# GNN layer: edge-message sums, grouped attention, feed-forward products and layer normalisation

A Trainium2 kernel in raw Bass, and a series of changes to it. Each change is traced through the code, then its result is given.

The kernel runs one schedule of 264 turns, and the Sync, Scalar, Vector and Tensor engines each walk it in their own instruction streams. In a turn the Tensor engine forms edge products in `EA`, the Scalar engine turns them into `msg` by a Relu, and every group of 1024 edges is summed through a one-hot product into `G`, copied to `agg`, transposed back into `G` and added by the Vector engine into `aggT`. Between these steps, attention over groups of 32 nodes runs slab by slab (512 nodes) through the single PSUM bank `XA`, with stages `q`, `k`, `sc`, `soft`, `v` and `av`. Node blocks then pass through `w1`, `B`, `z`, `m1`, `m2`, `T`, `log` and `y`. Counting semaphores order everything across engines, most waits being computed from a slab, block, group or product index.

## The inputs

The reference program's inputs, by name, type and shape:

~~~text
x: float32 [8192, 256]
src: int32 [131072]
dst: int32 [131072]
edge_attr_64: float32 [131072, 64]
L0_gnn_w_e: float32 [64, 256]
L0_gnn_b_e: float32 [256]
L0_gnn_w1: float32 [256, 256]
L0_gnn_b1: float32 [256]
L0_gnn_w2: float32 [256, 256]
L0_gnn_b2: float32 [256]
L0_gnn_bn1_g: float32 [256]
L0_gnn_bn1_b: float32 [256]
L0_gnn_in_w: float32 [768, 256]
L0_gnn_in_b: float32 [768]
L0_gnn_out_w: float32 [256, 256]
L0_gnn_out_b: float32 [256]
L0_gnn_bn2_g: float32 [256]
L0_gnn_bn2_b: float32 [256]
L0_gnn_m_w1: float32 [256, 512]
L0_gnn_m_b1: float32 [512]
L0_gnn_m_w2: float32 [512, 256]
L0_gnn_m_b2: float32 [256]
L0_gnn_bn3_g: float32 [256]
L0_gnn_bn3_b: float32 [256]
~~~

## The kernel

This version passes the check below. Parts that the changes do not touch are left out, as marked.

~~~python
from contextlib import ExitStack
import concourse.bass as bass
from concourse import mybir
fp32 = mybir.dt.float32
i32 = mybir.dt.int32
ALU = mybir.AluOpType
ACT = mybir.ActivationFunctionType
AX = mybir.AxisListType
N, C, E, ED = 8192, 256, 131072, 64
H, NPG = 4, 32
DH = C // H
CC = C // 128
P = 128
TG = 8
GE = TG * P
NG = E // GE
PG = TG // 2
NP = NG * PG
IT = 32
GI = NG // IT
TI = GI * PG // 2
ND = NP // 2
NB = N // IT
NX = 8
NM = 8
NEA = 3
AHEAD = 3
SLACK = 1
BN_SCALE = 1.0 / (1.0 + 1e-5) ** 0.5
LN_EPS = 1e-5
PER = N // NG
SUB = 2
TS = TG // SUB
W = P // SUB
FULL = 512
NJ = N // FULL
RB = FULL // P
V_INB, V_B1, V_B2, V_G1, V_A1, V_OB, V_G2, V_A2, V_MB1, V_MB2, V_G3, V_A3 = (
    0, 6, 8, 10, 12, 14, 16, 18, 20, 24, 26, 28)
NV = 30
NXT, NOT = 3, 2
SCALE_TURN, FOLD_TURN, BIAS_TURN = 9, 11, 12
HEADS = {"q": (0, 1), "k": (2, 3), "sc": (4, 6), "soft": (5, 7), "v": (8, 9), "av": (11, 13)}
HEADS_EARLY = {"q": (0, 1), "k": (2, 3), "sc": (4, 5), "soft": (5, 6), "v": (7, 8), "av": (9, 10)}
def heads_base(J):
    return max(16 * J - 12, 12 * J)
BLOCKS = [(FULL * J, FULL) for J in range(12)] + [
    (6144 + 256 * n, 256) for n in range(6)] + [(7680 + 128 * n, 128) for n in range(4)]
NODES = {"w1": (0, 1), "B": (3, 5), "z": (4, 6), "m1": (7, 8, 9, 10), "m2": (11, 13),
         "T": (14, 15), "log": (15, 16), "y": (16, 17), "xn": (8, 9), "out": (17, 18)}
NODES_256 = {"w1": (0,), "B": (1,), "z": (2,), "m1": (2, 3), "m2": (4,), "T": (5,), "log": (6,),
             "y": (7,), "xn": (2,), "out": (8,)}
FIRST_256 = {12: 213, 13: 219, 14: 225, 15: 231, 16: 237, 17: 245}
NODES_128 = {
    18: {"w1": (249,), "B": (250,), "z": (251,), "m1": (251,), "m2": (252,), "T": (253,),
         "log": (254,), "y": (255,), "xn": (249,), "out": (256,)},
    19: {"w1": (252,), "B": (253,), "z": (254,), "m1": (254,), "m2": (255,), "T": (256,),
         "log": (257,), "y": (258,), "xn": (), "out": (259,)},
    20: {"w1": (256,), "B": (257,), "z": (258,), "m1": (258,), "m2": (259,), "T": (260,),
         "log": (261,), "y": (262,), "xn": (254,), "out": (263,)},
    21: {"w1": (257,), "B": (258,), "z": (259,), "m1": (259,), "m2": (260,), "T": (261,),
         "log": (261,), "y": (262,), "xn": (), "out": (263,)},
}
LASTB = 21
SUMS = {(2 * n + 3 if n < NG - 4 else 2 * n + 2): n for n in range(NG)}
TURNS = 264
CHUNKS = {"w1": CC, "B": CC, "m1": 2 * CC, "m2": CC}
def uses(b, stage):
    w = BLOCKS[b][1]
    if stage == "T":
        return max(1, w // 256)
    return max(1, CHUNKS[stage] * w // FULL)
def before(b, stage):
    return sum(uses(n, stage) for n in range(b))
def chunks(b, stage, use):
    w = BLOCKS[b][1]
    per = CHUNKS[stage] // uses(b, stage)
    return [(per * use + n, slice(n * w, (n + 1) * w)) for n in range(per)]
def nodes_in(turn, stages):
    found = []
    for b in range(len(BLOCKS)):
        if b < 12:
            plan, base = NODES, 16 * b + 21
        elif b < 18:
            plan, base = NODES_256, FIRST_256[b]
        else:
            plan, base = NODES_128[b], 0
        found += [(b, s, n) for s in stages for n, at in enumerate(plan[s]) if base + at == turn]
    return found
def heads_in(turn, stages):
    found = []
    for J in range(NJ):
        plan = HEADS_EARLY if J < 3 else HEADS
        found += [(J, s, n) for s in stages for n, at in enumerate(plan[s])
                  if heads_base(J) + at == turn]
    return found
def covering(first, last):
    return max(b for b, (n0, w) in enumerate(BLOCKS) if n0 < last and n0 + w > first)
def stores_before(unit):
    return sum(2 if 256 * u >= 7680 else 1 for u in range(unit % 2, unit, 2))
class Kept:
    pass
def gnn_layer(nc, t, out):
    k = Kept()
    k.t, k.out = t, out
    k.sum_dram = nc.dram_tensor("sum_dram", (N, C), fp32, kind="Internal").ap()
    k.oT_dram = nc.dram_tensor("oT_dram", (IT, P, CC, NB), fp32, kind="Internal").ap()
    with ExitStack() as ctx:
        def sb(name, shape, dt=fp32):
            return ctx.enter_context(nc.sbuf_tensor(name, shape, dt))
        k.bank = [ctx.enter_context(nc.psum_tensor(f"bank{n}", [P, 512], fp32)) for n in range(8)]
        k.EA, k.G = k.bank[0:4], k.bank[4]
        k.X = k.bank[5:8]
        k.XA, k.XN, k.KB = k.X
        k.aggT = sb("aggT", [P, CC, N])
        k.ident, k.iota = sb("ident", [P, P]), sb("iota", [P, W])
        k.even, k.eps = sb("even", [P, 1]), sb("eps", [P, 1])
        k.vecT = sb("vecT", [P, NV])
        k.s12 = sb("s12", [P, 8])
        k.c0, k.c3, k.mb1 = sb("c0", [P, CC]), sb("c3", [P, CC]), sb("mb1", [P, 4])
        k.fold = sb("fold", [P, CC])
        k.base_i, k.bad_i = sb("base_i", [P, SUB, P], i32), sb("bad_i", [P, 1], i32)
        k.lohi = sb("lohi", [P, 6, SUB])
        k.bad = sb("bad", [P, 1])
        k.srcs = sb("srcs", [P, NG * TG], i32)
        k.rel = sb("rel", [P, NG, TG])
        k.we = sb("we", [P, C])
        k.iwT, k.owT = sb("iwT", [P, CC, 3 * C]), sb("owT", [P, CC, C])
        k.w1, k.w2 = sb("w1", [P, CC, C]), sb("w2", [P, CC, C])
        k.m1, k.m2 = sb("m1", [P, CC, 2 * C]), sb("m2", [P, 4, C])
        k.xg = sb("xg", [P, NX, 2 * C])
        k.ea = sb("ea", [P, NEA, 4 * P])
        k.msg = sb("msg", [P, NM, 2 * C])
        k.onehot = sb("onehot", [P, 2, TG, W])
        k.agg = sb("agg", [P, C])
        k.be_rows = k.agg
        k.xT = sb("xT", [P, NXT, CC, FULL])
        k.qT = sb("qT", [P, CC, FULL])
        k.kbd = sb("kbd", [P, CC, FULL // W, 2, W])
        k.vn = k.qT[:, :, :].rearrange("p c (a n) -> p (c a) n", n=C)
        k.dif, k.probT = sb("dif", [P, RB, H, NPG]), sb("probT", [P, 2, 2 * H, P])
        k.ex = k.prob = k.dif
        k.mx, k.sm, k.rs = sb("mx", [P, 2 * H]), sb("sm", [P, 2 * H]), sb("rs", [P, 2 * H])
        k.oT = sb("oT", [P, NOT, CC, FULL])
        k.h1, k.o = sb("h1", [P, CC, FULL]), sb("o", [P, CC, FULL])
        k.z, k.h2 = sb("z", [P, CC, FULL]), sb("h2", [P, 4, FULL])
        k.xn = sb("xn", [P, 2, 2, C])
        k.y = k.xn
        k.dst_g = k.h2[:, 0:2, :].rearrange("p c n -> p (c n)").bitcast(i32)
        k.dst_p = k.oT[:, 0, :, :].rearrange("p c (g t) -> p (c g) t", t=TG).bitcast(i32)
        k.gammas = k.xn[:, :, :, :].rearrange("p a b c -> p (a b) c")[:, 0:3, :]
        k.stats, k.mv = sb("stats", [P, 2, 2, 6]), sb("mv", [P, 2, 2, 2])
        k.logv, k.root = sb("logv", [P, 2, 2]), sb("root", [P, 2, 2])
        k.rstd, k.fix = sb("rstd", [P, 2]), sb("fix", [P, 2])
        program(nc, k)
def program(nc, k):
# ... lines 157 to 159 left out
    with ExitStack() as ctx:
        def sem(name):
            return ctx.enter_context(nc.semaphore(name))
# ... lines 163 to 198 left out
        def cols(b):
            w = BLOCKS[b][1]
            at = 0 if w == FULL else b % 2 * 256
            return slice(at, at + w)
        def part(b):
            n0, w = BLOCKS[b]
            return n0 // FULL, slice(n0 % FULL, n0 % FULL + w)
        def rows(b, use):
            n0, w = BLOCKS[b]
            first = n0 % 256 // P
            return n0 // 256 + use, slice(first, first + min(w, 256) // P)
        def bank(b, stage):
            if b == LASTB:
                return EA[("w1", "B", "m1", "m2", "T").index(stage) % 4]
            return k.XA if b in (18, 20) else k.XN
        @block.sync
        def _(sp):
            def load_ea(n):
                if n >= NEA:
                    sp.wait_ge(s_prod, 2 * (n - NEA) + 2)
                sp.dma_start(ea[:, n % NEA, :], t["ea"][n, :, :]).then_inc(s_ea[n % NEA], 16)
            def load_xT(J):
                if J >= NXT:
                    last = covering((J - NXT) * FULL, (J - NXT + 1) * FULL)
                    sp.wait_ge(s_o, before(last + 1, "B"))
                for two in range(2):
                    sp.dma_start(k.xT[:, J % NXT, :, two * NB:(two + 1) * NB],
                                 t["xT"][2 * J + two, :, :, :]).then_inc(s_xT[J % NXT], 16)
            def preload(i):
                if i >= 2:
                    sp.wait_ge(s_pre[i % 2], 16 * (i // 2))
                sp.dma_start(aggT[:, :, i * NB:(i + 1) * NB],
                             t["xT"][i, :, :, :]).then_inc(s_pre[i % 2], 16)
# ... lines 232 to 240 left out
            for turn in range(TURNS):
# ... lines 242 to 255 left out
                for b, stage, use in nodes_in(turn, ("out", "xn")):
                    unit, sub = rows(b, use)
                    if stage == "out":
                        row = BLOCKS[b][0] + use * 256
                        count = (sub.stop - sub.start) * P
                        sp.wait_ge(s_y, before(b, "T") + use + 1)
                        sp.dma_start(k.out[row:row + count, :].rearrange("(b p) c -> p b c", p=P),
                                     k.y[:, unit % 2, sub, :]).then_inc(s_out[unit % 2], 16)
                    else:
                        if unit < 2:
# ... lines 266 to 270 left out
            def stored():
                for n in range(2):
                    sp.wait_ge(s_out[n], 16 * stores_before(IT + n))
                for n in range(NOT):
                    sp.wait_ge(s_ost[n], 16 * (IT // NOT))
# ... lines 276 to 281 left out
        def _(pool):
            nc.gpsimd.memset(ident[:, :], 0.0).then_inc(s_ident, 1)
            pool.wait_ge(s_ident, 1)
            nc.gpsimd.affine_select(out=ident[:, :], in_=ident[:, :], compare_op=ALU.not_equal,
                                    fill=1.0, base=0, pattern=[[-1, P]],
                                    channel_multiplier=1).then_inc(s_ident, 1)
            nc.gpsimd.iota(k.iota[:, :], [[1, W]], base=0, channel_multiplier=0,
                           allow_small_or_imprecise_dtypes=True).then_inc(s_ident, 1)
            nc.gpsimd.iota(k.even[:, :], [[1, 1]], base=0, channel_multiplier=PER,
                           allow_small_or_imprecise_dtypes=True).then_inc(s_ident, 1)
            for q in range(NP):
                if q == 0:
# ... lines 294 to 309 left out
        def _(act):
            nc.scalar.preload_act_table_set("natural_log_exp_and_others")
            act.dma_start(k.be_rows[:, :], t["be_rows"]).then_inc(s_ber, 16)
            act.dma_start(k.we[:, :], t["we"]).then_inc(s_we, 16)
            act.dma_start(vecT[:, :], t["vec"]).then_inc(s_vec, 16)
            act.dma_start(k.iwT[:, :, :], t["in_w"]).then_inc(s_in, 16)
            act.dma_start(k.gammas[:, :, :], t["gammas"]).then_inc(s_gam, 16)
            act.dma_start(k.owT[:, :, :], t["out_w"]).then_inc(s_ow, 16)
            act.dma_start(k.w1[:, :, :], t["w1"]).then_inc(s_w1, 16)
            act.dma_start(k.w2[:, :, :], t["w2"]).then_inc(s_w2, 16)
            act.dma_start(k.m1[:, :, :], t["m1"]).then_inc(s_m1, 16)
            act.dma_start(k.m2[:, :, :], t["m2"]).then_inc(s_m2, 16)
            def message(q):
                act.wait_ge(s_prod, q // 2 + 1)
                nc.scalar.activation(msg[:, q % NM, :], EA[q % 4][:, :], ACT.Relu
                                     ).then_inc(s_msg, 1)
            def copy_agg(n):
                act.wait_ge(s_seg, n + 1)
                nc.scalar.copy(k.agg[:, :], G[:, 0:C]).then_inc(s_agg, 1)
            def attention(J, stage, n):
                X = k.XA
                if stage == "q":
                    if J == 0 and n == 0:
                        act.wait_ge(s_vec, 16)
                    act.wait_ge(s_qk, 4 * J + n + 1)
                    nc.scalar.activation(k.qT[:, n, :], X[:, :], ACT.Identity,
                                         bias=vecT[:, V_INB + n:V_INB + n + 1]).then_inc(s_qkc, 1)
                if stage == "k":
                    if J == 0 and n == 0:
                        act.wait_ge(s_kbd, 1)
                    act.wait_ge(s_qk, 4 * J + 2 + n + 1)
                    for h in range(2):
                        of = slice(h * DH, (h + 1) * DH)
                        ins = nc.scalar.activation(
                            k.kbd[of, n, :, h, :], X[of, :].rearrange("p (r n) -> p r n", n=W),
                            ACT.Identity, bias=vecT[of, V_INB + 2 + n:V_INB + 3 + n])
                    ins.then_inc(s_qkc, 1)
                if stage == "soft":
                    act.wait_ge(s_dif, 2 * J + n + 1)
                    nc.scalar.activation(k.ex[:, 2 * n:2 * n + 2, :, :],
                                         k.dif[:, 2 * n:2 * n + 2, :, :], ACT.Exp,
                                         scale=DH ** -0.5).then_inc(s_exp, 1)
                if stage == "v":
                    act.wait_ge(s_v, 2 * J + n + 1)
                    nc.scalar.copy(k.vn[:, 2 * n:2 * n + 2, :].rearrange("p b c -> p (b c)"),
                                   X[:, :]).then_inc(s_vc, 1)
                if stage == "av":
                    act.wait_ge(s_av, 2 * J + n + 1)
                    if J >= NOT and n == 0:
                        act.wait_ge(s_ost[J % NOT], 32 * (J // NOT))
                    nc.scalar.copy(k.oT[:, J % NOT, :, n * NB:(n + 1) * NB],
                                   X[:, :].rearrange("p (c n) -> p c n", c=CC)).then_inc(s_oc, 1)
            def node(b, stage, use):
                at = cols(b)
                if stage == "w1":
                    act.wait_ge(s_p1, before(b, "w1") + use + 1)
                    for c, of in chunks(b, "w1", use):
                        ins = nc.scalar.activation(k.h1[:, c, at], bank(b, "w1")[:, of], ACT.Relu,
                                                   bias=vecT[:, V_B1 + c:V_B1 + c + 1])
                    ins.then_inc(s_h1, 1)
                if stage == "z":
                    act.wait_ge(s_o, before(b, "B") + use + 1)
                    if b == 0 and use == 0:
                        act.wait_ge(s_bias, 1)
                    for c, _ in chunks(b, "B", use):
                        ins = nc.scalar.activation(k.z[:, c, at], k.o[:, c, at], ACT.Identity,
                                                   bias=k.c3[:, c:c + 1], scale=s12[:, 4 + c:5 + c])
                    ins.then_inc(s_z, 1)
                if stage == "m1":
                    act.wait_ge(s_p3, before(b, "m1") + use + 1)
                    for c, of in chunks(b, "m1", use):
                        ins = nc.scalar.activation(k.h2[:, c, at], bank(b, "m1")[:, of], ACT.Relu,
                                                   bias=k.mb1[:, c:c + 1])
                    ins.then_inc(s_h2, 1)
                if stage == "log":
                    v = before(b, "T") + use
                    _, sub = rows(b, use)
                    act.wait_ge(s_mv, v + 1)
                    nc.scalar.activation(k.logv[:, v % 2, sub], k.mv[:, v % 2, sub, 1], ACT.Ln,
                                         bias=k.eps[:, 0:1]).then_inc(s_log, 1)
                    act.wait_ge(s_log, v + 1)
                    nc.scalar.activation(k.root[:, v % 2, sub], k.logv[:, v % 2, sub], ACT.Exp,
                                         scale=-0.5).then_inc(s_root, 1)
            for turn in range(TURNS):
                for q in (2 * turn, 2 * turn + 1):
                    if q < NP:
                        message(q)
                if turn in SUMS:
                    copy_agg(SUMS[turn])
                for J, stage, n in heads_in(turn, ("q", "k", "soft", "v", "av")):
                    attention(J, stage, n)
                for b, stage, use in nodes_in(turn, ("z", "w1", "m1", "log")):
                    node(b, stage, use)
            with act.If(act.value_load(k.bad_i[0:1, 0:1], min_val=0, max_val=1) > 0):
                act.wait_ge(s_go, 1)
                general_scalar(nc, k, g, act)
        @block.vector
        def _(dve):
            made, soft = [0], [0]
            def step_of(ins):
                ins.then_inc(s_own, 1)
                made[0] += 1
            def settle():
                dve.wait_ge(s_own, made[0])
            def soft_of(ins):
                ins.then_inc(s_soft, 1)
                soft[0] += 1
            lo, hi, base, bad, span, off = (k.lohi[:, n, :] for n in range(6))
            even = k.even[:, 0:1].to_broadcast([P, SUB])
            X = k.XN
# ... lines 420 to 442 left out
            settle()
            nc.vector.tensor_copy(lo, k.bad[:, 0:1].to_broadcast([P, SUB])).then_inc(s_base, 1)
            dve.wait_ge(s_baseT, 1)
            dve.wait_ge(s_dstp, 16)
# ... lines 447 to 459 left out
            def weights(turn):
                if turn == SCALE_TURN:
                    dve.wait_ge(s_gam, 16)
                    dve.wait_ge(s_ow, 16)
                    dve.wait_ge(s_w2, 16)
                    dve.wait_ge(s_m2, 16)
                    for n, (w, blocks) in enumerate(((k.w2, CC), (k.owT, CC), (k.m2, 4))):
                        ins = nc.vector.scalar_tensor_tensor(
                            w[:, :, :], w[:, :, :], BN_SCALE,
                            k.gammas[:, n:n + 1, :].to_broadcast([P, blocks, C]),
                            ALU.mult, ALU.mult)
                    ins.then_inc(s_scaled, 1)
                    dve.wait_ge(s_vec, 16)
                    for n, v in enumerate((V_G1, V_G2, V_G3)):
                        ins = nc.vector.tensor_scalar(s12[:, 2 * n:2 * n + 2], vecT[:, v:v + 2],
                                                      BN_SCALE, None, ALU.mult)
                    step_of(ins)
                if turn == FOLD_TURN:
                    settle()
                    nc.vector.tensor_tensor(s12[:, 6:8], s12[:, 0:2], s12[:, 2:4], ALU.add)
                    nc.vector.tensor_tensor(k.c0[:, :], s12[:, 0:2], vecT[:, V_B2:V_B2 + 2],
                                            ALU.mult)
                    nc.vector.tensor_tensor(k.fold[:, :], s12[:, 2:4], vecT[:, V_OB:V_OB + 2],
                                            ALU.mult)
                    step_of(nc.vector.tensor_tensor(k.c3[:, :], vecT[:, V_A1:V_A1 + 2],
                                                    vecT[:, V_A2:V_A2 + 2], ALU.add))
                    settle()
                    step_of(nc.vector.tensor_tensor(k.c0[:, :], k.c0[:, :], k.fold[:, :], ALU.add))
                    settle()
                    step_of(nc.vector.tensor_tensor(k.c0[:, :], k.c0[:, :], k.c3[:, :], ALU.add))
                    settle()
                    dve.wait_ge(s_fold, 1)
                    nc.vector.tensor_tensor(k.c0[:, :], k.c0[:, :], X[:, 0:2], ALU.add
                                            ).then_inc(s_c0, 1)
                    dve.wait_ge(s_c0, 1)
                    step_of(nc.vector.tensor_tensor(k.c3[:, :], k.c0[:, :],
                                                    vecT[:, V_MB2:V_MB2 + 2], ALU.add))
                    settle()
                    step_of(nc.vector.tensor_tensor(k.c3[:, :], k.c3[:, :], s12[:, 4:6], ALU.mult))
                    settle()
                    nc.vector.tensor_tensor(k.c3[:, :], k.c3[:, :], vecT[:, V_A3:V_A3 + 2],
                                            ALU.add)
                if turn == BIAS_TURN:
                    dve.wait_ge(s_mc, 1)
                    nc.vector.tensor_tensor(k.mb1[:, :], X[:, 4:8], vecT[:, V_MB1:V_MB1 + 4],
                                            ALU.add).then_inc(s_bias, 1)
# ... lines 506 to 516 left out
            def make_onehot(n):
                if n >= 2:
                    dve.wait_ge(s_seg, n - 1)
                nc.vector.tensor_tensor(
                    onehot[:, n % 2, :, :],
                    KB[:, C:C + W].unsqueeze(1).to_broadcast([P, TG, W]),
                    k.rel[:, n, :].unsqueeze(2).to_broadcast([P, TG, W]),
                    ALU.is_equal).then_inc(s_oh, 1)
            def add_agg(n):
                at = [nc.vector.value_load(k.base_i[0:1, sub, n:n + 1], min_val=0, max_val=N - W)
                      for sub in range(SUB)]
                dve.wait_ge(s_aggT, n + 1)
                if n:
                    dve.wait_ge(s_added, n)
                if n == 0:
                    for m in range(AHEAD - 1):
                        dve.wait_ge(s_pre[m], 16)
                block = n // GI + AHEAD - 1
                if n % GI == 0 and block < IT:
                    dve.wait_ge(s_pre[block % 2], 16 * (block // 2 + 1))
                sums = G[:, 0:C].rearrange("p (c n) -> p c n", n=P)
                for sub in range(SUB):
                    if sub:
                        dve.wait_ge(s_half, n + 1)
                    window = aggT[:, :, bass.ds(at[sub], W)]
                    nc.vector.tensor_tensor(window, sums[:, :, sub * W:(sub + 1) * W], window,
                                            ALU.add).then_inc(s_added if sub else s_half, 1)
            def attention(J, stage, n):
                quarter = [slice(m * NPG, (m + 1) * NPG) for m in range(P // NPG)]
                scores = k.XA[:, :].rearrange("p (a n) -> p a n", n=W)
                dif = k.dif[:, 2 * n:2 * n + 2, :, :].rearrange("p r h n -> p (r h) n")
                if stage == "sc":
                    dve.wait_ge(s_sc, 2 * J + n + 1)
                    for m, g in enumerate(quarter):
                        own = slice(m % 2 * NPG, m % 2 * NPG + NPG)
                        ins = nc.vector.tensor_reduce(k.mx[g, :], scores[g, :, own], AX.X, ALU.max)
                    soft_of(ins)
                    dve.wait_ge(s_soft, soft[0])
                    for m, g in enumerate(quarter):
                        own = slice(m % 2 * NPG, m % 2 * NPG + NPG)
                        ins = nc.vector.tensor_tensor(
                            dif[g, :, :], scores[g, :, own],
                            k.mx[g, :].unsqueeze(2).to_broadcast([NPG, 2 * H, NPG]), ALU.subtract)
                    ins.then_inc(s_dif, 1)
                if stage == "soft":
                    prob = k.prob[:, 2 * n:2 * n + 2, :, :].rearrange("p r h n -> p (r h) n")
                    dve.wait_ge(s_exp, 2 * J + n + 1)
                    soft_of(nc.vector.tensor_reduce(k.sm[:, :], prob, AX.X, ALU.add))
                    dve.wait_ge(s_soft, soft[0])
                    soft_of(nc.vector.reciprocal(k.rs[:, :], k.sm[:, :]))
                    dve.wait_ge(s_soft, soft[0])
                    soft_of(nc.vector.tensor_tensor(
                        prob, prob, k.rs[:, :].unsqueeze(2).to_broadcast([P, 2 * H, NPG]),
                        ALU.mult))
                    dve.wait_ge(s_soft, soft[0])
                    for g in quarter:
                        ins = nc.vector.transpose(
                            k.probT[g, n, :, g],
                            k.prob[g, 2 * n:2 * n + 2, :, :].rearrange("p r h n -> p (r h) n"))
                    ins.then_inc(s_prob, 1)
            def node(b, stage, use):
                at = cols(b)
                J, of_slab = part(b)
                if stage == "B":
                    dve.wait_ge(s_p2, before(b, "B") + use + 1)
                    for c, of in chunks(b, "B", use):
                        ins = nc.vector.scalar_tensor_tensor(
                            k.o[:, c, at], k.xT[:, J % NXT, c, of_slab], s12[:, 6 + c:7 + c],
                            bank(b, "B")[:, of], ALU.mult, ALU.add)
                    ins.then_inc(s_o, 1)
                if stage == "m2":
                    dve.wait_ge(s_p4, before(b, "m2") + use + 1)
                    if use == 0:
                        dve.wait_ge(s_z, before(b + 1, "B"))
                    for c, of in chunks(b, "m2", use):
                        ins = nc.vector.tensor_tensor(k.z[:, c, at], bank(b, "m2")[:, of],
# ... lines 593 to 633 left out
            for turn in range(TURNS):
# ... lines 635 to 637 left out
                if turn == 0:
                    nc.vector.memset(k.kbd[0:DH, :, :, 1, :], 0.0)
                    nc.vector.memset(k.kbd[DH:P, :, :, 0, :], 0.0).then_inc(s_kbd, 1)
                if turn == 1:
                    step_of(nc.vector.memset(k.probT[:, :, :, :], 0.0))
                    settle()
                if turn - 1 in SUMS:
                    add_agg(SUMS[turn - 1])
                if turn % 2 == 1 and 1 <= turn // 2 < NG:
                    make_onehot(turn // 2)
                weights(turn)
                for J, stage, n in heads_in(turn, ("sc", "soft")):
                    attention(J, stage, n)
                for b, stage, use in nodes_in(turn, ("B", "m2", "T", "y")):
                    node(b, stage, use)
            with dve.If(dve.value_load(k.bad_i[0:1, 0:1], min_val=0, max_val=1) > 0):
# ... lines 654 to 656 left out
        def _(pe):
            def product(to, blocks, stationary, moving, start=True, stop=True, skip=False):
                for c in range(blocks):
                    ins = nc.tensor.matmul(to, stationary(c), moving(c),
                                           start=start and c == 0, stop=stop and c == blocks - 1,
                                           skip_group_check=skip)
                return ins
            X = k.XN
# ... lines 665 to 676 left out
            def products(d):
                n, h = d // 2, d % 2
                if h == 0:
                    pe.wait_ge(s_ea[n % NEA], 16 * (n // NEA + 1))
                pe.wait_ge(s_seed, 2 * d + 2)
                for two in range(2):
                    for pair in range(2):
                        rows = slice(pair * ED, (pair + 1) * ED)
                        at = (2 * h + two) * P
                        ins = nc.tensor.matmul(EA[(2 * d + pair) % 4][:, two * C:(two + 1) * C],
                                               ea[rows, n % NEA, at:at + P], k.we[rows, :],
                                               start=False, stop=True,
                                               skip_group_check=True)
                ins.then_inc(s_prod, 1)
            def sum_group(n):
                pe.wait_ge(s_msg, PG * (n + 1))
                pe.wait_ge(s_oh, n + 1)
                if n:
                    pe.wait_ge(s_added, n)
                for tile in range(TS):
                    for sub in range(SUB):
                        at = sub * TS + tile
                        q, two = PG * n + at // 2, at % 2
                        ins = nc.tensor.matmul(G[sub * W:(sub + 1) * W, 0:C],
                                               onehot[:, n % 2, at, :],
                                               msg[:, q % NM, two * C:(two + 1) * C],
                                               start=tile == 0, stop=tile == TS - 1)
                ins.then_inc(s_seg, 1)
            def transpose_agg(n):
                pe.wait_ge(s_agg, n + 1)
                for c in range(CC):
                    ins = nc.tensor.transpose(G[:, c * P:(c + 1) * P],
                                              k.agg[:, c * P:(c + 1) * P], ident[:, :])
                ins.then_inc(s_aggT, 1)
            def weights(turn):
                if turn == FOLD_TURN:
                    pe.wait_ge(s_scaled, 1)
                    pe.wait_ge(s_vec, 16)
                    pe.wait_ge(s_spread, 1)
                    for b in range(CC):
                        ins = product(X[:, b:b + 1], CC,
                                      lambda c: k.owT[:, c, b * P:(b + 1) * P],
                                      lambda c: vecT[:, V_INB + 4 + c:V_INB + 5 + c])
                    ins.then_inc(s_fold, 1)
                if turn == BIAS_TURN:
                    pe.wait_ge(s_c0, 1)
                    pe.wait_ge(s_m1, 16)
                    for b in range(4):
                        ins = product(X[:, 4 + b:5 + b], CC,
                                      lambda c: k.m1[:, c, b * P:(b + 1) * P],
                                      lambda c: k.c0[:, c:c + 1])
                    ins.then_inc(s_mc, 1)
            def attention(J, stage, n):
                xT, XA = k.xT[:, J % NXT, :, :], k.XA
                if stage in ("q", "k"):
                    m = n if stage == "q" else 2 + n
                    if m == 0:
                        if J == 0:
                            pe.wait_ge(s_in, 16)
                        else:
                            pe.wait_ge(s_oc, 2 * J)
                        pe.wait_ge(s_xT[J % NXT], 32 * (J // NXT + 1))
                    else:
                        pe.wait_ge(s_qkc, 4 * J + m)
                    product(XA[:, :], CC, lambda c: k.iwT[:, c, m * P:(m + 1) * P],
                            lambda c: xT[:, c, :]).then_inc(s_qk, 1)
                if stage == "sc":
                    if n == 0:
                        pe.wait_ge(s_qkc, 4 * J + 4)
                    else:
                        pe.wait_ge(s_dif, 2 * J + n)
                    for r in range(2):
                        for c in range(CC):
                            for m in range(2):
                                two = 4 * n + 2 * r + m
                                col = r * C + c * P
                                ins = nc.tensor.matmul(
                                    XA[m * W:(m + 1) * W, col:col + P],
                                    k.qT[:, c, two * W:(two + 1) * W],
                                    k.kbd[:, c, two, :, :].rearrange("p h n -> p (h n)"),
                                    start=True, stop=True)
                    ins.then_inc(s_sc, 1)
                if stage == "v":
                    if n == 0:
                        pe.wait_ge(s_dif, 2 * J + 2)
                    else:
                        pe.wait_ge(s_vc, 2 * J + 1)
                    for b in range(2):
                        r = (2 * n + b) * P
                        ins = product(XA[:, b * C:(b + 1) * C], CC,
                                      lambda c: xT[:, c, r:r + P],
                                      lambda c: k.iwT[:, c, 2 * C:3 * C])
                    ins.then_inc(s_v, 1)
                if stage == "av":
                    if n == 0:
                        pe.wait_ge(s_vc, 2 * J + 2)
                    else:
                        pe.wait_ge(s_oc, 2 * J + 1)
                    pe.wait_ge(s_prob, 2 * J + n + 1)
                    for b in range(2):
                        for h in range(H):
                            at, col = DH * (h % 2), h // 2 * NB + b * P
                            ins = nc.tensor.matmul(XA[at:at + DH, col:col + P],
                                                   k.vn[:, 2 * n + b, h * DH:(h + 1) * DH],
                                                   k.probT[:, n, b * H + h, :],
                                                   start=True, stop=True)
                    ins.then_inc(s_av, 1)
            def node(b, stage, use):
# ... lines 785 to 787 left out
                if stage == "w1":
                    if use:
                        pe.wait_ge(s_h1, before(b, "w1") + use)
                    else:
                        if b == 0:
                            pe.wait_ge(s_w1, 16)
                            pe.wait_ge(s_bias, 1)
                        elif b < 18:
                            pe.wait_ge(s_r, before(b, "T"))
                        elif b == 18:
                            pe.wait_ge(s_oc, 2 * NJ)
                        elif b < LASTB:
                            pe.wait_ge(s_r, before(b - 1, "T"))
                        pe.wait_ge(s_added, min((n0 + w) // PER + SLACK, NG))
                    for c, of in chunks(b, "w1", use):
                        ins = product(to[:, of], CC, lambda a: k.w1[:, a, c * P:(c + 1) * P],
                                      lambda a: aggT[:, a, n0:n0 + w])
                    ins.then_inc(s_p1, 1)
                if stage == "B":
                    early = b == LASTB
                    if use:
                        pe.wait_ge(s_o, before(b, "B") + use)
                    else:
                        pe.wait_ge(s_oc, (n0 + w + NB - 1) // NB)
# ... lines 812 to 816 left out
                    if not use:
                        pe.wait_ge(s_h1, before(b + 1, "w1"))
                    for c, of in chunks(b, "B", use):
                        if not early:
# ... lines 821 to 825 left out
                if stage == "m1":
                    if use:
                        pe.wait_ge(s_h2, before(b, "m1") + use)
                    else:
                        pe.wait_ge(s_o, before(b + 1, "B"))
                    for c, of in chunks(b, "m1", use):
                        ins = product(to[:, of], CC, lambda a: k.m1[:, a, c * P:(c + 1) * P],
                                      lambda a: k.o[:, a, at])
                    ins.then_inc(s_p3, 1)
                if stage == "m2":
                    if use:
                        pe.wait_ge(s_yT, before(b, "m2") + use)
                    else:
                        pe.wait_ge(s_h2, before(b + 1, "m1"))
                    for c, of in chunks(b, "m2", use):
                        ins = product(to[:, of], 4, lambda a: k.m2[:, a, c * P:(c + 1) * P],
                                      lambda a: k.h2[:, a, at])
                    ins.then_inc(s_p4, 1)
                if stage == "T":
                    if use:
                        pe.wait_ge(s_r, before(b, "T") + use)
                    else:
                        pe.wait_ge(s_yT, before(b + 1, "m2"))
                    for n in range(min(w, 256) // P):
                        row = at.start + use * 256 + n * P
                        for c in range(CC):
                            ins = nc.tensor.transpose(to[:, n * C + c * P:n * C + (c + 1) * P],
                                                      k.z[:, c, row:row + P], ident[:, :])
                    ins.then_inc(s_t, 1)
            for turn in range(TURNS):
                if turn < ND:
                    products(turn)
                if turn - 1 in SUMS:
                    transpose_agg(SUMS[turn - 1])
                if turn in SUMS:
                    sum_group(SUMS[turn])
                weights(turn)
                for J, stage, n in heads_in(turn, ("q", "k", "sc", "v", "av")):
                    attention(J, stage, n)
                for b, stage, use in nodes_in(turn, ("T", "m2", "m1", "B", "w1")):
                    node(b, stage, use)
            with pe.If(pe.value_load(k.bad_i[0:1, 0:1], min_val=0, max_val=1) > 0):
                pe.wait_ge(s_go, 1)
                general_tensor(nc, k, g, pe)
class General:
    TILES, BLOCKS = E // P, N // P
# ... lines 872 to 897 left out
def general_sync(nc, k, g, sp):
# ... lines 899 to 904 left out
    sp.dma_start(b.we[0:ED, :], t["we"][0:ED, :]).then_inc(g.we, 16)
    sp.dma_start(b.we[ED:ED + 1, :], t["be_rows"][0:1, :]).then_inc(g.we, 16)
    with sp.Fori(0, g.TILES) as n:
        sp.wait_ge(g.free, n + 1)
# ... lines 909 to 952 left out
def general_scalar(nc, k, g, act):
    b, X = General.buffers(k), k.X
    with act.Fori(0, g.TILES) as n:
        act.wait_ge(g.T, n + 1)
        nc.scalar.copy(b.featT[0:ED, :], k.bank[0][0:ED, 0:P]).then_inc(g.featT, 1)
    with act.Fori(0, IT) as j:
        act.wait_ge(g.p1, j + 1)
        for c in range(CC):
            ins = nc.scalar.activation(k.h1[:, c, 0:NB], X[2][:, c * NB:(c + 1) * NB], ACT.Relu,
                                       bias=k.vecT[:, V_B1 + c:V_B1 + c + 1])
        ins.then_inc(g.h1, 1)
        act.wait_ge(g.o, j + 1)
        for c in range(CC):
# ... lines 966 to 969 left out
        for c in range(4):
            ins = nc.scalar.activation(k.h2[:, c, 0:NB], X[c // 2][:, c % 2 * NB:(c % 2 + 1) * NB],
                                       ACT.Relu, bias=k.mb1[:, c:c + 1])
        ins.then_inc(g.h2, 1)
        act.wait_ge(g.norm, 6 * j + 3)
        nc.scalar.activation(k.logv[:, 0, :], k.mv[:, 0, :, 1], ACT.Ln, bias=k.eps[:, 0:1]
# ... lines 976 to 978 left out
def general_vector(nc, k, g, dve):
# ... lines 980 to 984 left out
    with dve.Fori(0, g.TILES) as n:
# ... lines 986 to 994 left out
        dve.wait_ge(g.chain, 4 * n + 2)
        nc.vector.tensor_reduce(b.earlier, b.same_low, AX.X, ALU.max).then_inc(g.chain, 1)
        dve.wait_ge(g.chain, 4 * n + 3)
        nc.vector.scalar_tensor_tensor(b.to_f, b.earlier, float(N), b.dst_f, ALU.mult, ALU.add
# ... lines 999 to 1004 left out
        dve.wait_ge(g.msg, 2 * n + 1)
        nc.vector.tensor_scalar(b.msg, b.msg, 0.0, None, ALU.max).then_inc(g.msg, 1)
        dve.wait_ge(g.sum, n + 1)
        dve.wait_ge(g.rows, 16 * n + 16)
# ... lines 1009 to 1053 left out
def general_tensor(nc, k, g, pe):
# ... lines 1055 to 1057 left out
    with pe.Fori(0, g.TILES) as n:
        pe.wait_ge(g.dst, n + 1)
        nc.tensor.transpose(bank[1][:, 0:P], b.dst_f.to_broadcast([P, P]), ident[:, :])
        nc.tensor.transpose(bank[0][0:ED, 0:P], b.feat, ident[:, :]).then_inc(g.T, 1)
        pe.wait_ge(g.featT, n + 1)
        nc.tensor.matmul(bank[2][:, 0:C], b.featT, b.we, start=True, stop=True
                         ).then_inc(g.prod, 1)
        pe.wait_ge(g.msg, 2 * n + 2)
        nc.tensor.matmul(bank[3][:, 0:C], b.same, b.msg, start=True, stop=True).then_inc(g.sum, 1)
    with pe.Fori(0, g.BLOCKS) as n:
        pe.wait_ge(g.block, 16 * n + 16)
# ... lines 1069 to 1072 left out
        ins.then_inc(g.blockT, 1)
    def product(to, blocks, stationary, moving, start=True, stop=True):
        for c in range(blocks):
            ins = nc.tensor.matmul(to, stationary(c), moving(c), start=start and c == 0,
                                   stop=stop and c == blocks - 1)
        return ins
    pe.wait_ge(g.placed, g.BLOCKS + 1)
    with pe.Fori(0, IT) as j:
# ... lines 1081 to 1086 left out
        ins.then_inc(g.p1, 1)
        pe.wait_ge(g.h1, j + 1)
        pe.sem_inc(g.turn, 1)
        for n in range(CC):
# ... lines 1091 to 1101 left out
        ins.then_inc(g.p3, 1)
        pe.wait_ge(g.h2, j + 1)
        pe.wait_ge(g.z, j + 1)
        pe.sem_inc(g.turn, 1)
# ... lines 1106 to 1113 left out
def kernel(**inputs):
# ... lines 1115 to 1118 left out
    def w(name):
        return np.asarray(inputs["L0_gnn_" + name])
    def by_row(a):
        return a.reshape(-1, P, a.shape[-1]).transpose(1, 0, 2)
# ... lines 1123 to 1142 left out
    for name, a in laid.items():
        a = np.ascontiguousarray(a)
        arrays[f"in_{name}_dram"] = a
        t[name] = nc.dram_tensor(f"in_{name}_dram", a.shape, _mybir.dt.from_np(a.dtype),
                                 kind="ExternalInput").ap()
    out = nc.dram_tensor("out_0_dram", (N, C), fp32, kind="ExternalOutput").ap()
# ... lines 1149 to 1152 left out
~~~

## The check

Each version is built for the chip and then run in the instruction-level simulator with its race detector on. The run must end, and the outputs must be finite and agree with the reference within bounds. A version can fail by a data race (a PSUM bank conflict among them), a semaphore race, a deadlock, NaN or inf, wrong values, a read of memory that it has not written, or a refusal by the build. The simulator fills memory that was never written with NaN and refuses most reads of bytes that still belong to an earlier tile.

## Change 1, to the kernel above

~~~diff
--- before.py
+++ after.py
@@ -22,7 +22,7 @@
 ND = NP // 2
 NB = N // IT
 NX = 8
-NM = 8
+NM = 10
 NEA = 3
 AHEAD = 3
 SLACK = 1
@@ -46,7 +46,7 @@
     return max(16 * J - 12, 12 * J)
 BLOCKS = [(FULL * J, FULL) for J in range(12)] + [
     (6144 + 256 * n, 256) for n in range(6)] + [(7680 + 128 * n, 128) for n in range(4)]
-NODES = {"w1": (0, 1), "B": (3, 5), "z": (4, 6), "m1": (7, 8, 9, 10), "m2": (11, 13),
+NODES = {"w1": (0, 1), "B": (3, 5), "z": (6, 7), "m1": (7, 8, 9, 10), "m2": (11, 13),
          "T": (14, 15), "log": (15, 16), "y": (16, 17), "xn": (8, 9), "out": (17, 18)}
 NODES_256 = {"w1": (0,), "B": (1,), "z": (2,), "m1": (2, 3), "m2": (4,), "T": (5,), "log": (6,),
              "y": (7,), "xn": (2,), "out": (8,)}
@@ -62,7 +62,17 @@
          "log": (261,), "y": (262,), "xn": (), "out": (263,)},
 }
 LASTB = 21
-SUMS = {(2 * n + 3 if n < NG - 4 else 2 * n + 2): n for n in range(NG)}
+PAIRS = 61
+SINGLES = {245: 121, 247: 122, 249: 123, 250: 124, 252: 125, 254: 126, 256: 127}
+def summed(turn):
+    if turn in SINGLES:
+        return (SINGLES[turn],)
+    m = turn // 4
+    if turn % 4 == 2 and m < PAIRS:
+        return (2 * m - 1, 2 * m) if m else (0,)
+    return ()
+def added(turn):
+    return summed(turn - 1) if turn - 1 in SINGLES else summed(turn - 2) if turn % 4 == 0 and 0 < turn <= 4 * PAIRS else ()
 TURNS = 264
 CHUNKS = {"w1": CC, "B": CC, "m1": 2 * CC, "m2": CC}
 def uses(b, stage):
@@ -98,6 +108,10 @@
     return max(b for b, (n0, w) in enumerate(BLOCKS) if n0 < last and n0 + w > first)
 def stores_before(unit):
     return sum(2 if 256 * u >= 7680 else 1 for u in range(unit % 2, unit, 2))
+def half(n):
+    return slice(0, C) if n % 2 else slice(C, 2 * C)
+def copies(n):
+    return (n + 1) // 2 + 1 if n < 2 * PAIRS - 1 else PAIRS + n - (2 * PAIRS - 1) + 1
 class Kept:
     pass
 def gnn_layer(nc, t, out):
@@ -132,8 +146,8 @@
         k.ea = sb("ea", [P, NEA, 4 * P])
         k.msg = sb("msg", [P, NM, 2 * C])
         k.onehot = sb("onehot", [P, 2, TG, W])
-        k.agg = sb("agg", [P, C])
-        k.be_rows = k.agg
+        k.agg = sb("agg", [P, 2 * C])
+        k.be_rows = k.agg[:, 0:C]
         k.xT = sb("xT", [P, NXT, CC, FULL])
         k.qT = sb("qT", [P, CC, FULL])
         k.kbd = sb("kbd", [P, CC, FULL // W, 2, W])
@@ -143,7 +157,7 @@
         k.mx, k.sm, k.rs = sb("mx", [P, 2 * H]), sb("sm", [P, 2 * H]), sb("rs", [P, 2 * H])
         k.oT = sb("oT", [P, NOT, CC, FULL])
         k.h1, k.o = sb("h1", [P, CC, FULL]), sb("o", [P, CC, FULL])
-        k.z, k.h2 = sb("z", [P, CC, FULL]), sb("h2", [P, 4, FULL])
+        k.z, k.h2 = k.h1, sb("h2", [P, 4, FULL])
         k.xn = sb("xn", [P, 2, 2, C])
         k.y = k.xn
         k.dst_g = k.h2[:, 0:2, :].rearrange("p c n -> p (c n)").bitcast(i32)
@@ -323,9 +337,10 @@
                 act.wait_ge(s_prod, q // 2 + 1)
                 nc.scalar.activation(msg[:, q % NM, :], EA[q % 4][:, :], ACT.Relu
                                      ).then_inc(s_msg, 1)
-            def copy_agg(n):
-                act.wait_ge(s_seg, n + 1)
-                nc.scalar.copy(k.agg[:, :], G[:, 0:C]).then_inc(s_agg, 1)
+            def copy_agg(groups):
+                of = slice(0, 2 * C) if len(groups) == 2 else half(groups[0])
+                act.wait_ge(s_seg, groups[-1] + 1)
+                nc.scalar.copy(k.agg[:, of], G[:, of]).then_inc(s_agg, 1)
             def attention(J, stage, n):
                 X = k.XA
                 if stage == "q":
@@ -368,7 +383,7 @@
                                                    bias=vecT[:, V_B1 + c:V_B1 + c + 1])
                     ins.then_inc(s_h1, 1)
                 if stage == "z":
-                    act.wait_ge(s_o, before(b, "B") + use + 1)
+                    act.wait_ge(s_o, before(b + 1, "B"))
                     if b == 0 and use == 0:
                         act.wait_ge(s_bias, 1)
                     for c, _ in chunks(b, "B", use):
@@ -394,8 +409,8 @@
                 for q in (2 * turn, 2 * turn + 1):
                     if q < NP:
                         message(q)
-                if turn in SUMS:
-                    copy_agg(SUMS[turn])
+                if summed(turn):
+                    copy_agg(summed(turn))
                 for J, stage, n in heads_in(turn, ("q", "k", "soft", "v", "av")):
                     attention(J, stage, n)
                 for b, stage, use in nodes_in(turn, ("z", "w1", "m1", "log")):
@@ -641,8 +656,8 @@
                 if turn == 1:
                     step_of(nc.vector.memset(k.probT[:, :, :, :], 0.0))
                     settle()
-                if turn - 1 in SUMS:
-                    add_agg(SUMS[turn - 1])
+                for n in added(turn):
+                    add_agg(n)
                 if turn % 2 == 1 and 1 <= turn // 2 < NG:
                     make_onehot(turn // 2)
                 weights(turn)
@@ -691,22 +706,22 @@
             def sum_group(n):
                 pe.wait_ge(s_msg, PG * (n + 1))
                 pe.wait_ge(s_oh, n + 1)
-                if n:
+                if n % 2 or n > 2 * PAIRS - 2:
                     pe.wait_ge(s_added, n)
                 for tile in range(TS):
                     for sub in range(SUB):
                         at = sub * TS + tile
                         q, two = PG * n + at // 2, at % 2
-                        ins = nc.tensor.matmul(G[sub * W:(sub + 1) * W, 0:C],
+                        ins = nc.tensor.matmul(G[sub * W:(sub + 1) * W, half(n)],
                                                onehot[:, n % 2, at, :],
                                                msg[:, q % NM, two * C:(two + 1) * C],
                                                start=tile == 0, stop=tile == TS - 1)
                 ins.then_inc(s_seg, 1)
             def transpose_agg(n):
-                pe.wait_ge(s_agg, n + 1)
+                pe.wait_ge(s_agg, copies(n))
                 for c in range(CC):
-                    ins = nc.tensor.transpose(G[:, c * P:(c + 1) * P],
-                                              k.agg[:, c * P:(c + 1) * P], ident[:, :])
+                    at = slice(half(n).start + c * P, half(n).start + (c + 1) * P)
+                    ins = nc.tensor.transpose(G[:, at], k.agg[:, at], ident[:, :])
                 ins.then_inc(s_aggT, 1)
             def weights(turn):
                 if turn == FOLD_TURN:
@@ -855,10 +870,10 @@
             for turn in range(TURNS):
                 if turn < ND:
                     products(turn)
-                if turn - 1 in SUMS:
-                    transpose_agg(SUMS[turn - 1])
-                if turn in SUMS:
-                    sum_group(SUMS[turn])
+                for n in added(turn):
+                    transpose_agg(n)
+                for n in summed(turn):
+                    sum_group(n)
                 weights(turn)
                 for J, stage, n in heads_in(turn, ("q", "k", "sc", "v", "av")):
                     attention(J, stage, n)
~~~

The change sums groups in pairs into two halves of `G`, copies a pair in one `copy_agg`, raises `NM` to 10, aliases `k.z` to `k.h1` and moves `z` later. Two things are to be checked: whether every `msg` slot and `G` half is fully read before it is rewritten, and whether each `h1` value is read before `z` overwrites it, and each `z` value before the next `w1`.

`message` rewrites slot `q % NM` and waits only for `s_prod`, so `products(q // 2)` is the guard. Group `2 * m - 1` starts at q = 8m - 4 and is summed in turn 4m + 2; ten slots put the rewrite behind the products of turn 4m + 3. Matmuls complete in program order (the Trainium skill, "TensorE: Matmul & The Clock Gate"), so the slots hold.

For `G`, `half(0)` is `slice(C, 2 * C)`: group 0's sum, copy and transpose all use columns 256 to 511. In turn 4 `add_agg(0)` still takes `sums = G[:, 0:C]`. Columns 0 to 255 first receive group 1, whose `sum_group` waits for `s_added` 1, raised only by that same add. The add therefore reads unwritten PSUM. A second fault, `transpose_agg(2)` writing the bank while `add_agg(1)` reads it, starts only in turn 8.

`z` now waits for every `B` result of its block, and each `T` precedes, on the Tensor engine, the `w1` that reuses its columns (turns 256 and 257 at the tightest). The alias holds.

Verdict: it reads memory that it has not written, or goes out of bounds.

Result: the version read memory that it had not written, or went out of bounds.

~~~text
RuntimeError: Attempt to read data for psum tensor bank4 (id: 5) accessed memory that's uninitialized
~~~

## Change 2, to the kernel above

~~~diff
--- before.py
+++ after.py
@@ -345,7 +345,7 @@
                             ACT.Identity, bias=vecT[of, V_INB + 2 + n:V_INB + 3 + n])
                     ins.then_inc(s_qkc, 1)
                 if stage == "soft":
-                    act.wait_ge(s_dif, 2 * J + n + 1)
+                    act.wait_ge(s_dif, 4 * J + 2 * n + 2)
                     nc.scalar.activation(k.ex[:, 2 * n:2 * n + 2, :, :],
                                          k.dif[:, 2 * n:2 * n + 2, :, :], ACT.Exp,
                                          scale=DH ** -0.5).then_inc(s_exp, 1)
~~~

The change makes the Scalar engine's `soft` stage wait for `s_dif` to reach `4 * J + 2 * n + 2` instead of `2 * J + n + 1`. Two things are to be checked: whether the `sc` stages issued by then raise `s_dif` to that count for every `J` and `n`, and whether no increment that this wait needs depends on work queued behind it.

Each `sc` stage on the Vector engine ends in one `ins.then_inc(s_dif, 1)`, and both turn tables list two `sc` steps, so slab J leaves `s_dif` at 2J + 2. For J = 0, n = 0 the new count is 2: the steps of turns 4 and 5 supply it, and the Tensor engine's second `sc` needs only `s_dif` 1. For J = 0, n = 1 the count is 4, while slab 0 supplies 2.

Increments three and four belong to slab 1. Its first `sc` on the Vector engine waits for `s_sc` 3. The Tensor engine raises that only after `pe.wait_ge(s_qkc, 4 * J + 4)`, which is 8. Slab 0 gave `s_qkc` four; numbers five to eight come from the Scalar engine's `q` and `k` of turns 12 to 15, in the same stream behind the `soft` parked in turn 6.

The Vector engine is closed off as well: its own `soft` of turn 6 waits for `s_exp` 2, which that parked activation would raise, and it stands ahead of slab 1's `sc` in turn 16. The circle has no way out.

Verdict: it deadlocks.

Result: the version deadlocked.

~~~text
DeadlockException: Deadlock detected!
simulate(): machine quiescent with 59 timeline(s) still parked — deadlock:
  core 0 I-13826: parked on DeviceAcquire { device: Engine { engine: PE, component: WAIT_STAGE }, role: OTHER, parts: DeviceParts { mask: 65535, mode: 0 } }
  core 0 I-13826: parked on SemWait { wait: SyncWait { sync_type: semaphore, id: 137, ant_name: Some("s_x_seeded"), wait_mode: sem_ge_imm, wait_value: Some(18), wait_reg: None }, receive_overhead_ns: 29 }
  core 0 I-13827: parked on DeviceAcquire { device: Engine { engine: PE, component: WAIT_STAGE }, role: OTHER, parts: DeviceParts { mask: 65535, mode: 0 } }
  core 0 I-13828: parked on DeviceAcquire { device: Engine { engine: PE, component: WAIT_STAGE }, role: OTHER, parts: DeviceParts { mask: 65535, mode: 0 } }
[cut]
~~~

## Change 3, to the kernel above

~~~diff
--- before.py
+++ after.py
@@ -40,8 +40,10 @@
 NV = 30
 NXT, NOT = 3, 2
 SCALE_TURN, FOLD_TURN, BIAS_TURN = 9, 11, 12
-HEADS = {"q": (0, 1), "k": (2, 3), "sc": (4, 6), "soft": (5, 7), "v": (8, 9), "av": (11, 13)}
-HEADS_EARLY = {"q": (0, 1), "k": (2, 3), "sc": (4, 5), "soft": (5, 6), "v": (7, 8), "av": (9, 10)}
+HEADS = {"q": (0, 1), "k": (2, 3), "sc": (4, 5, 7, 8), "soft": (6, 9), "v": (10, 11),
+         "av": (13, 15)}
+HEADS_EARLY = {"q": (0, 1), "k": (2, 3), "sc": (4, 5, 6, 7), "soft": (6, 8), "v": (8, 9),
+               "av": (10, 11)}
 def heads_base(J):
     return max(16 * J - 12, 12 * J)
 BLOCKS = [(FULL * J, FULL) for J in range(12)] + [
@@ -136,11 +138,11 @@
         k.be_rows = k.agg
         k.xT = sb("xT", [P, NXT, CC, FULL])
         k.qT = sb("qT", [P, CC, FULL])
-        k.kbd = sb("kbd", [P, CC, FULL // W, 2, W])
+        k.kbd = sb("kbd", [P, CC, RB, 2, P])
         k.vn = k.qT[:, :, :].rearrange("p c (a n) -> p (c a) n", n=C)
         k.dif, k.probT = sb("dif", [P, RB, H, NPG]), sb("probT", [P, 2, 2 * H, P])
         k.ex = k.prob = k.dif
-        k.mx, k.sm, k.rs = sb("mx", [P, 2 * H]), sb("sm", [P, 2 * H]), sb("rs", [P, 2 * H])
+        k.mx, k.sm, k.rs = sb("mx", [P, H]), sb("sm", [P, 2 * H]), sb("rs", [P, 2 * H])
         k.oT = sb("oT", [P, NOT, CC, FULL])
         k.h1, k.o = sb("h1", [P, CC, FULL]), sb("o", [P, CC, FULL])
         k.z, k.h2 = sb("z", [P, CC, FULL]), sb("h2", [P, 4, FULL])
@@ -341,7 +343,7 @@
                     for h in range(2):
                         of = slice(h * DH, (h + 1) * DH)
                         ins = nc.scalar.activation(
-                            k.kbd[of, n, :, h, :], X[of, :].rearrange("p (r n) -> p r n", n=W),
+                            k.kbd[of, n, :, h, :], X[of, :].rearrange("p (r n) -> p r n", n=P),
                             ACT.Identity, bias=vecT[of, V_INB + 2 + n:V_INB + 3 + n])
                     ins.then_inc(s_qkc, 1)
                 if stage == "soft":
@@ -543,20 +545,17 @@
                                             ALU.add).then_inc(s_added if sub else s_half, 1)
             def attention(J, stage, n):
                 quarter = [slice(m * NPG, (m + 1) * NPG) for m in range(P // NPG)]
-                scores = k.XA[:, :].rearrange("p (a n) -> p a n", n=W)
-                dif = k.dif[:, 2 * n:2 * n + 2, :, :].rearrange("p r h n -> p (r h) n")
+                scores = k.XA[:, :].rearrange("p (h n) -> p h n", n=P)
                 if stage == "sc":
-                    dve.wait_ge(s_sc, 2 * J + n + 1)
-                    for m, g in enumerate(quarter):
-                        own = slice(m % 2 * NPG, m % 2 * NPG + NPG)
-                        ins = nc.vector.tensor_reduce(k.mx[g, :], scores[g, :, own], AX.X, ALU.max)
+                    dve.wait_ge(s_sc, 4 * J + n + 1)
+                    for g in quarter:
+                        ins = nc.vector.tensor_reduce(k.mx[g, :], scores[g, :, g], AX.X, ALU.max)
                     soft_of(ins)
                     dve.wait_ge(s_soft, soft[0])
-                    for m, g in enumerate(quarter):
-                        own = slice(m % 2 * NPG, m % 2 * NPG + NPG)
+                    for g in quarter:
                         ins = nc.vector.tensor_tensor(
-                            dif[g, :, :], scores[g, :, own],
-                            k.mx[g, :].unsqueeze(2).to_broadcast([NPG, 2 * H, NPG]), ALU.subtract)
+                            k.dif[g, n, :, :], scores[g, :, g],
+                            k.mx[g, :].unsqueeze(2).to_broadcast([NPG, H, NPG]), ALU.subtract)
                     ins.then_inc(s_dif, 1)
                 if stage == "soft":
                     prob = k.prob[:, 2 * n:2 * n + 2, :, :].rearrange("p r h n -> p (r h) n")
@@ -744,21 +743,16 @@
                     if n == 0:
                         pe.wait_ge(s_qkc, 4 * J + 4)
                     else:
-                        pe.wait_ge(s_dif, 2 * J + n)
-                    for r in range(2):
-                        for c in range(CC):
-                            for m in range(2):
-                                two = 4 * n + 2 * r + m
-                                col = r * C + c * P
-                                ins = nc.tensor.matmul(
-                                    XA[m * W:(m + 1) * W, col:col + P],
-                                    k.qT[:, c, two * W:(two + 1) * W],
-                                    k.kbd[:, c, two, :, :].rearrange("p h n -> p (h n)"),
-                                    start=True, stop=True)
+                        pe.wait_ge(s_dif, 4 * J + n)
+                    for c in range(CC):
+                        ins = nc.tensor.matmul(
+                            XA[:, c * 2 * P:(c + 1) * 2 * P], k.qT[:, c, n * P:(n + 1) * P],
+                            k.kbd[:, c, n, :, :].rearrange("p h n -> p (h n)"),
+                            start=True, stop=True)
                     ins.then_inc(s_sc, 1)
                 if stage == "v":
                     if n == 0:
-                        pe.wait_ge(s_dif, 2 * J + 2)
+                        pe.wait_ge(s_dif, 4 * J + 4)
                     else:
                         pe.wait_ge(s_vc, 2 * J + 1)
                     for b in range(2):
~~~

The change computes scores per 128-row block in four `sc` steps per slab instead of two, with new `HEADS` turns, a reshaped `kbd` and a smaller `mx`. Two things are to be checked: whether `scores[g, :, g]` selects each row's own group for all four heads, and whether the `soft` wait on `s_dif` covers both `sc` steps that write the `k.dif` blocks it reads.

The view `"p (h n) -> p h n"` with `n=P` cuts `XA` into four runs of 128 columns. Product `c` fills columns 256c to 256c + 255 from `kbd[:, c, n, :, :]`, whose two halves hold heads 2c and 2c + 1, each zero on the other head's partitions. Run h is thus head h. In `scores[g, :, g]` the first `g` picks 32 query rows and the last picks the same 32 keys of the block, so each row gets its own group for all four heads.

One `sc` step now writes one block, `k.dif[g, n, :, :]`, and raises `s_dif` by one. The Scalar engine's `soft` n still reads two, `k.dif[:, 2 * n:2 * n + 2, :, :]`, after `act.wait_ge(s_dif, 2 * J + n + 1)`. For J = 0, n = 0 that count is 1: block 0 is done, block 1 is not.

Turns order nothing between engines. `message(13)`, just ahead, reaches `products(6)` behind the second `sc`, which itself awaited only `s_dif` 1. The Exp can read block 1 of `dif` while the Vector engine's subtraction is writing it.

Verdict: it fails with a data race.

Result: the version failed with a data race.

~~~text
RaceCondition: Single-core race (core 0)
READ(dif) without proper synchronization with prior op WRITE(dif) which is DVE instruction #54, but this READ is only synchronized with DVE instructions through #48.
Prior Instruction I-6375 : DVE TensorTensor wait:S[s_softmax_chain]>=2 out=[dt.float32@dif_set+128:[[512, 32], [1, 128]]] in=[dt.float32@bank5_set:[[512, 32], [128, 4], [1, 32]], dt.float32@mx_set:[[4, 32], [1, 4], [0, 32]]] op=AluOpType.subtract 
Current Instruction I-4147 : ACT Activation wait:S[s_scores_shifted]>=1 out=[dt.float32@dif_set:[[512, 128], [1, 256]]] in=[dt.float32@dif_set:[[512, 128], [1, 256]], 0, 0.125, 0] func=ActivationFunctionType.Exp  update:S[s_exp]++1
~~~

## Change 4, to the kernel above

~~~diff
--- before.py
+++ after.py
@@ -40,8 +40,10 @@
 NV = 30
 NXT, NOT = 3, 2
 SCALE_TURN, FOLD_TURN, BIAS_TURN = 9, 11, 12
-HEADS = {"q": (0, 1), "k": (2, 3), "sc": (4, 6), "soft": (5, 7), "v": (8, 9), "av": (11, 13)}
-HEADS_EARLY = {"q": (0, 1), "k": (2, 3), "sc": (4, 5), "soft": (5, 6), "v": (7, 8), "av": (9, 10)}
+HEADS = {"q": (0, 1), "k": (2, 3), "sc": (4, 5, 7, 8), "soft": (6, 9), "v": (10, 11),
+         "av": (13, 15)}
+HEADS_EARLY = {"q": (0, 1), "k": (2, 3), "sc": (4, 5, 6, 7), "soft": (6, 8), "v": (8, 9),
+               "av": (10, 11)}
 def heads_base(J):
     return max(16 * J - 12, 12 * J)
 BLOCKS = [(FULL * J, FULL) for J in range(12)] + [
@@ -136,11 +138,11 @@
         k.be_rows = k.agg
         k.xT = sb("xT", [P, NXT, CC, FULL])
         k.qT = sb("qT", [P, CC, FULL])
-        k.kbd = sb("kbd", [P, CC, FULL // W, 2, W])
+        k.kbd = sb("kbd", [P, CC, RB, 2, P])
         k.vn = k.qT[:, :, :].rearrange("p c (a n) -> p (c a) n", n=C)
         k.dif, k.probT = sb("dif", [P, RB, H, NPG]), sb("probT", [P, 2, 2 * H, P])
         k.ex = k.prob = k.dif
-        k.mx, k.sm, k.rs = sb("mx", [P, 2 * H]), sb("sm", [P, 2 * H]), sb("rs", [P, 2 * H])
+        k.mx, k.sm, k.rs = sb("mx", [P, H]), sb("sm", [P, 2 * H]), sb("rs", [P, 2 * H])
         k.oT = sb("oT", [P, NOT, CC, FULL])
         k.h1, k.o = sb("h1", [P, CC, FULL]), sb("o", [P, CC, FULL])
         k.z, k.h2 = sb("z", [P, CC, FULL]), sb("h2", [P, 4, FULL])
@@ -341,11 +343,11 @@
                     for h in range(2):
                         of = slice(h * DH, (h + 1) * DH)
                         ins = nc.scalar.activation(
-                            k.kbd[of, n, :, h, :], X[of, :].rearrange("p (r n) -> p r n", n=W),
+                            k.kbd[of, n, :, h, :], X[of, :].rearrange("p (r n) -> p r n", n=P),
                             ACT.Identity, bias=vecT[of, V_INB + 2 + n:V_INB + 3 + n])
                     ins.then_inc(s_qkc, 1)
                 if stage == "soft":
-                    act.wait_ge(s_dif, 2 * J + n + 1)
+                    act.wait_ge(s_dif, 4 * J + 2 * n + 2)
                     nc.scalar.activation(k.ex[:, 2 * n:2 * n + 2, :, :],
                                          k.dif[:, 2 * n:2 * n + 2, :, :], ACT.Exp,
                                          scale=DH ** -0.5).then_inc(s_exp, 1)
@@ -543,20 +545,17 @@
                                             ALU.add).then_inc(s_added if sub else s_half, 1)
             def attention(J, stage, n):
                 quarter = [slice(m * NPG, (m + 1) * NPG) for m in range(P // NPG)]
-                scores = k.XA[:, :].rearrange("p (a n) -> p a n", n=W)
-                dif = k.dif[:, 2 * n:2 * n + 2, :, :].rearrange("p r h n -> p (r h) n")
+                scores = k.XA[:, :].rearrange("p (h n) -> p h n", n=P)
                 if stage == "sc":
-                    dve.wait_ge(s_sc, 2 * J + n + 1)
-                    for m, g in enumerate(quarter):
-                        own = slice(m % 2 * NPG, m % 2 * NPG + NPG)
-                        ins = nc.vector.tensor_reduce(k.mx[g, :], scores[g, :, own], AX.X, ALU.max)
+                    dve.wait_ge(s_sc, 4 * J + n + 1)
+                    for g in quarter:
+                        ins = nc.vector.tensor_reduce(k.mx[g, :], scores[g, :, g], AX.X, ALU.max)
                     soft_of(ins)
                     dve.wait_ge(s_soft, soft[0])
-                    for m, g in enumerate(quarter):
-                        own = slice(m % 2 * NPG, m % 2 * NPG + NPG)
+                    for g in quarter:
                         ins = nc.vector.tensor_tensor(
-                            dif[g, :, :], scores[g, :, own],
-                            k.mx[g, :].unsqueeze(2).to_broadcast([NPG, 2 * H, NPG]), ALU.subtract)
+                            k.dif[g, n, :, :], scores[g, :, g],
+                            k.mx[g, :].unsqueeze(2).to_broadcast([NPG, H, NPG]), ALU.subtract)
                     ins.then_inc(s_dif, 1)
                 if stage == "soft":
                     prob = k.prob[:, 2 * n:2 * n + 2, :, :].rearrange("p r h n -> p (r h) n")
@@ -744,21 +743,16 @@
                     if n == 0:
                         pe.wait_ge(s_qkc, 4 * J + 4)
                     else:
-                        pe.wait_ge(s_dif, 2 * J + n)
-                    for r in range(2):
-                        for c in range(CC):
-                            for m in range(2):
-                                two = 4 * n + 2 * r + m
-                                col = r * C + c * P
-                                ins = nc.tensor.matmul(
-                                    XA[m * W:(m + 1) * W, col:col + P],
-                                    k.qT[:, c, two * W:(two + 1) * W],
-                                    k.kbd[:, c, two, :, :].rearrange("p h n -> p (h n)"),
-                                    start=True, stop=True)
+                        pe.wait_ge(s_dif, 4 * J + n)
+                    for c in range(CC):
+                        ins = nc.tensor.matmul(
+                            XA[:, c * 2 * P:(c + 1) * 2 * P], k.qT[:, c, n * P:(n + 1) * P],
+                            k.kbd[:, c, n, :, :].rearrange("p h n -> p (h n)"),
+                            start=True, stop=True)
                     ins.then_inc(s_sc, 1)
                 if stage == "v":
                     if n == 0:
-                        pe.wait_ge(s_dif, 2 * J + 2)
+                        pe.wait_ge(s_dif, 4 * J + 4)
                     else:
                         pe.wait_ge(s_vc, 2 * J + 1)
                     for b in range(2):
~~~

The change computes scores per 128-row block in four `sc` steps per slab, reshapes `kbd` and `mx`, moves the `HEADS` turns and rewrites the `s_sc` and `s_dif` waits. Two things are to be checked: whether every wait on `s_dif` matches four increments per slab and can be met in the new turn order, and whether `scores[g, :, g]` selects each row's own group for all four heads.

A slab has four `sc` steps and each raises `s_dif` once, so slab J takes it from 4J to 4J + 4. The Tensor engine's step n waits for 4J + n, the steps before it. `soft` n waits for 4J + 2n + 2, which covers steps 2n and 2n + 1, the two `dif` blocks it reads. `v` waits for 4J + 4, all of them.

In `HEADS_EARLY` the Vector engine's stream runs `sc` at 4, 5, 6, then `soft` at 6, `sc` at 7, `soft` at 8. The first `soft` needs the steps at 4 and 5, the second also those at 6 and 7. `HEADS` gives 4, 5, `soft` 6, then 7, 8, `soft` 9, with `v` at 10. Every count is supplied by work already ahead in the stream.

`scores` splits `XA` into four runs of 128 columns. Product `c` fills runs 2c and 2c + 1 from the two halves of `kbd[:, c, n, :, :]`, each zero on the other head's partitions. In `scores[g, :, g]` both `g` are the same 32 indices, rows and keys of one block, so all four heads get their own group.

Verdict: it passes the check.

Result: the version passed the check.

## Change 5, on top of change 4

~~~diff
--- before.py
+++ after.py
@@ -752,7 +752,7 @@
                     ins.then_inc(s_sc, 1)
                 if stage == "v":
                     if n == 0:
-                        pe.wait_ge(s_dif, 4 * J + 4)
+                        pe.wait_ge(s_dif, 2 * J + 2)
                     else:
                         pe.wait_ge(s_vc, 2 * J + 1)
                     for b in range(2):
~~~

The change lowers the count of `s_dif` that the Tensor engine awaits before the first `v` product of a slab from `4 * J + 4` to `2 * J + 2`. Two things are to be checked: whether the Vector engine has finished reading the last `sc` scores from `XA` before `v` overwrites them, and whether all `sc` reads of `qT` finish before the copy into `k.vn`.

In the version it starts from, a slab's four `sc` steps raise `s_dif` from 4J to 4J + 4, each increment following the Vector engine's reads of `XA`. The Tensor engine's last `sc`, n = 3, already waits for 4J + 3. A `v` that waits for `2 * J + 2` then asks 2 for J = 0, a count met before that `sc` was issued; for J = 1 it asks 4, which slab 0 alone supplies.

So the wait adds nothing. After the fourth `sc` raises `s_sc` to 4, the Vector engine starts `tensor_reduce` on `scores[g, :, g]`, and the `v` product may write `XA[:, b * C:(b + 1) * C]` meanwhile. Both touch one PSUM bank over the same partitions. The Trainium skill, "PSUM — Partial Sum Buffer", says the hardware does not arbitrate this: it raises an error and the reads can be wrong.

`k.vn` is a view of `qT`. Its copy waits for `s_v`, raised by the last `v` matmul; that page also states that matmuls complete in program order, so all `sc` reads of `qT` are over. Of the two, only the scores are at risk.

Verdict: it fails with a data race.

Result: the version failed with a data race.

~~~text
PsumBankConflict: PSUM bank conflict (core 0): PE WRITE(bank5) and the earlier DVE READ(bank5) both use PSUM bank 5, partitions 0-31, and nothing orders them: the earlier instruction is DVE instruction #80 and engine PE is only synchronized with DVE instructions through #78. Two engines may not access one 2048-byte PSUM bank within the same 32-partition quadrant at the same time, reads included and whether or not their bytes overlap (here partitions 0-31 on DVE and 0-127 on PE): the bank is one single-ported RAM per partition and the hardware does not arbitrate. On trn2 the NEFF runs to completion and NRT reports TRAINIUM_NC_ERROR_TYPE_PSUM_COLLISION (NRT_EXEC_COMPLETED_WITH_ERR, code 1004), a colliding read can return corrupted data and a colliding Activation or DVE write is mostly dropped; measured for every pairing of a PE write, an Activation read or write and a DVE read or write in one block, clean across quadrants and across banks. Order the two with a semaphore wait, or put them on different banks. (neuron-cc's scheduler fences such pairs, in a pass concourse does not run; Tile serializes the accesses to each PSUM bank.)
[cut]
~~~
